# A change to a kernel

A Trainium2 kernel in Tile. Each change is traced through the code before it is run; then its result is given, and at the end why.

## The inputs

The reference program's inputs, by name, type and shape:

~~~text
L0_attn_hidden_states: float32 [16, 512, 256]
L0_attn_W_in: float32 [256, 1024]
L0_attn_conv_w: float32 [4, 512]
L0_attn_conv_b: float32 [512]
L0_attn_W_x: float32 [512, 48]
L0_attn_W_dt: float32 [16, 512]
L0_attn_b_dt: float32 [512]
L0_attn_A_log: float32 [512, 16]
L0_attn_D: float32 [512]
L0_attn_W_out: float32 [512, 256]
L0_ffn_w_gate: float32 [704, 256]
L0_ffn_w_up: float32 [704, 256]
L0_ffn_w_down: float32 [256, 704]
L1_attn_Wq: float32 [256, 256]
L1_attn_bq: float32 [256]
L1_attn_Wk: float32 [256, 256]
L1_attn_bk: float32 [256]
L1_attn_Wv: float32 [256, 256]
L1_attn_bv: float32 [256]
L1_attn_Wo: float32 [256, 256]
L1_attn_bo: float32 [256]
L1_ffn_base_w: float32 [256, 256]
L1_ffn_base_b: float32 [256]
L1_ffn_lora_A: float32 [256, 8]
L1_ffn_lora_B: float32 [8, 8, 256]
L1_ffn_router_w: float32 [8, 256]
L1_ffn_router_b: float32 [8]
~~~

## The kernel

This version passes the check below. Parts that the changes do not touch are left out, as marked.

~~~python
from contextlib import ExitStack
import concourse.bass as bass
import concourse.tile as tile
from concourse import mybir
from concourse._compat import with_exitstack
from concourse.masks import make_identity
F32 = mybir.dt.float32
BF16 = mybir.dt.bfloat16
AF = mybir.ActivationFunctionType
ALU = mybir.AluOpType
AX = mybir.AxisListType
PSUM = bass.MemoryType.PSUM
P = 128
NB, SEQ, D = 16, 512, 256
NC4 = SEQ // P
KD = D // P
DFF = 704
KF = 6
BLK = 16
DI = 512
NDC = DI // P
NS = 16
DTR = 16
DCONV = 4
NH, HD = 16, 16
NE, NR = 8, 8
NX = NE * NR + 1
EPS = 1e-5
MASKED = -1e30
# ... lines 30 to 61 left out
):
    nc = tc.nc
    const = ctx.enter_context(tc.tile_pool(name="const", bufs=1))
    lnp = ctx.enter_context(tc.tile_pool(name="ln", bufs=2))
    ident = const.tile([P, P], F32, name="ident")
    make_identity(nc, ident)
    ones = const.tile([1, P], F32, name="ones")
    nc.gpsimd.memset(ones, 1.0)
    eps = const.tile([P, 1], F32, name="eps")
    nc.gpsimd.memset(eps, EPS)
    xs = []
    for b in range(NB):
        xb = const.tile([P, NC4, D], F32, name=f"x{b}", tag=f"x{b}")
        xs.append(xb)
    def load_x(b):
        nc.sync.dma_start(out=xs[b], in_=hidden[b].rearrange("(c p) d -> p c d", p=P))
    def store_x(b):
        nc.sync.dma_start(out=out[b].rearrange("(c p) d -> p c d", p=P), in_=xs[b])
    def layernorm(b):
        x = xs[b]
        st = lnp.tile([P, NC4, 6], F32, name="st", tag="st")
        mv = lnp.tile([P, NC4, 2], F32, name="mv", tag="mv")
# ... lines 84 to 86 left out
        sd = lnp.tile([P, NC4], F32, name="sd", tag="sd")
        nc.scalar.activation(sd, mv[:, :, 1], AF.Sqrt, bias=eps)
        rs = lnp.tile([P, NC4], F32, name="rs", tag="rs")
        nc.vector.reciprocal(rs, sd)
        xh = lnp.tile([P, NC4, D], F32, name="xh", tag="xh")
        for c in range(NC4):
# ... lines 93 to 95 left out
            )
        return xh
    def transpose_seq(xh, dst, psum_pool, tag):
        for k in range(KD):
            pt = psum_pool.tile([P, SEQ], F32, name="pt", tag=tag)
            for c in range(NC4):
                nc.tensor.transpose(
                    pt[:, c * P : (c + 1) * P], xh[:, c, k * P : (k + 1) * P], ident
                )
            nc.scalar.copy(dst[:, k, :], pt)
    BIG = float(2 ** 22)
    def quantise(pool, src, dst, n):
# ... lines 108 to 110 left out
        ns = pool.tile([P, nb], F32, name="ns", tag="q_ns")
        nc.vector.tensor_reduce(
            ns, s3, axis=AX.X, op=ALU.max, apply_absolute_value=True
        )
        nc.vector.tensor_scalar(ns, ns, -1.0 / 6.0, -1e-12, op0=ALU.mult, op1=ALU.min)
        ri = pool.tile([P, nb], F32, name="ri", tag="q_ri")
        nc.vector.reciprocal(ri, ns)
        nc.vector.tensor_scalar(ri, ri, 2.0 ** -24 - 1.0, None, op0=ALU.mult)
        v = pool.tile([P, n], F32, name="v", tag="q_v")
# ... lines 120 to 123 left out
        c = pool.tile([P, n], F32, name="c", tag="q_c")
# ... lines 125 to 131 left out
    def ffn_weights(wpool):
        wgT = wpool.tile([P, KD, DFF], F32, name="wgT")
        wuT = wpool.tile([P, KD, DFF], F32, name="wuT")
        wdT = wpool.tile([P, KF, D], F32, name="wdT")
        with tc.tile_pool(name="wq", bufs=1) as wq, tc.tile_pool(
            name="wq_ps", bufs=2, space=PSUM
        ) as wps:
            nfull = DFF // P
            rest = DFF - nfull * P
            for src, dst in ((w_gate, wgT), (w_up, wuT)):
                raw = wq.tile([P, KF, D], F32, name="raw", tag="raw", bufs=2)
# ... lines 143 to 148 left out
                q = wq.tile([P, KF, D], F32, name="q", tag="q", bufs=2)
# ... lines 150 to 154 left out
                for k in range(KD):
                    for c0, c1 in ((0, 4), (4, KF)):
                        pt = wps.tile([P, 4, P], F32, name="pt", tag="pt")
                        for c in range(c0, c1):
                            nc.tensor.transpose(
                                pt[:, c - c0, :], q[:, c, k * P : (k + 1) * P], ident
                            )
# ... lines 162 to 166 left out
            raw = wq.tile([P, KD, DFF], F32, name="rawd", tag="raw", bufs=2)
            nc.sync.dma_start(out=raw, in_=w_down.rearrange("(c p) k -> p c k", p=P))
            q = wq.tile([P, KD, DFF], F32, name="qd", tag="q", bufs=2)
# ... lines 170 to 174 left out
            for f in range(KF):
                fw = min(P, DFF - f * P)
                pt = wps.tile([P, 4, P], F32, name="pt", tag="pt")
                for c in range(KD):
                    nc.tensor.transpose(
                        pt[:fw, c, :], q[:, c, f * P : f * P + fw], ident
                    )
                nc.scalar.copy(
                    wdT[:fw, f, :].rearrange("p (c m) -> p c m", c=KD), pt[:fw, :KD, :]
                )
        return wgT, wuT, wdT
    def ffn_phase(weights, first):
        wgT, wuT, wdT = weights
        HF = DFF // 2
        with tc.tile_pool(name="f", bufs=2) as fp, tc.tile_pool(
            name="f_ps", bufs=2, space=PSUM
        ) as ps:
            xTs, hs, hqs = {}, {}, {}
            def make_x(b):
                xh = layernorm(b)
                xq = fp.tile([P, NC4, D], F32, name="xq", tag="xq")
                yield from quantise(
                    fp, xh.rearrange("p c d -> p (c d)"),
                    xq.rearrange("p c d -> p (c d)"), NC4 * D,
                )
                yield
                xT = fp.tile([P, KD, SEQ], F32, name="xT", tag="xT")
                transpose_seq(xq, xT, ps, "tr")
                xTs[b] = xT
            def make_h(b, pair, j):
                xT, h = xTs[b], hs[b, pair]
                c = pair * 2 + j
                for half in range(2):
                    cols = slice(half * HF, (half + 1) * HF)
                    g = ps.tile([P, HF], F32, name="g", tag="g")
                    u = ps.tile([P, HF], F32, name="u", tag="u")
                    for dst, w in ((g, wgT), (u, wuT)):
                        for k in range(KD):
                            nc.tensor.matmul(
                                dst, lhsT=xT[:, k, c * P : (c + 1) * P],
                                rhs=w[:, k, cols], start=(k == 0), stop=(k == KD - 1),
                            )
                    sl = fp.tile([P, HF], F32, name="sl", tag="sl", bufs=3)
                    nc.scalar.activation(sl, g, AF.Silu)
                    nc.vector.tensor_tensor(h[:, j, cols], sl, u, op=ALU.mult)
            def quantise_h(b, pair):
                h = hs.pop((b, pair))
                hq = fp.tile([P, 2, DFF], F32, name="hq", tag="hq")
                hqs[b, pair] = hq
                yield from quantise(
                    fp, h.rearrange("p c f -> p (c f)"),
                    hq.rearrange("p c f -> p (c f)"), 2 * DFF,
                )
            def make_o(b, pair, j):
                hq = hqs[b, pair]
                c = pair * 2 + j
                hT = fp.tile([P, KF, P], F32, name="hT", tag="hT")
                for f0, f1 in ((0, 4), (4, KF)):
                    pt = ps.tile([P, 4, P], F32, name="pt", tag="tr")
                    for f in range(f0, f1):
                        fw = min(P, DFF - f * P)
                        nc.tensor.transpose(
                            pt[:fw, f - f0, :], hq[:, j, f * P : f * P + fw], ident
                        )
# ... lines 239 to 243 left out
                o = ps.tile([P, D], F32, name="o", tag="o")
                for f in range(KF):
                    fw = min(P, DFF - f * P)
                    nc.tensor.matmul(
                        o, lhsT=hT[:fw, f, :], rhs=wdT[:fw, f, :],
                        start=(f == 0), stop=(f == KF - 1),
# ... lines 250 to 257 left out
            for _ in make_x(0):
                pass
            units = [(b, pair) for b in range(NB) for pair in range(2)]
            ahead = iter(())
            for n in range(len(units) + 2):
                H = units[n] if n < len(units) else None
                Q = units[n - 1] if 0 <= n - 1 < len(units) else None
                O = units[n - 2] if n >= 2 else None
                if H and H[1] == 0:
                    if first and H[0] + 3 < NB:
                        load_x(H[0] + 3)
                    ahead = make_x(H[0] + 1) if H[0] + 1 < NB else iter(())
                quant = quantise_h(*Q) if Q else iter(())
                if H:
                    hs[H] = fp.tile([P, 2, DFF], F32, name="h", tag="h")
# ... lines 273 to 280 left out
                if O:
                    make_o(*O, 1)
                    del hqs[O]
                next(ahead, None)
    def mamba_phase():
        with tc.tile_pool(name="mw", bufs=1) as mw, tc.tile_pool(
            name="m1", bufs=1
        ) as m1, tc.tile_pool(name="m2", bufs=2) as m2, tc.tile_pool(
            name="m_y", bufs=1, space=PSUM
        ) as ps_y, tc.tile_pool(name="m_c", bufs=1, space=PSUM) as ps_c, tc.tile_pool(
            name="m_da", bufs=2, space=PSUM
        ) as ps_da, tc.tile_pool(name="m_ps", bufs=1, space=PSUM) as ps, tc.tile_pool(
            name="m_d", bufs=2, space=bass.MemoryType.DRAM
        ) as md:
            w_in = mw.tile([P, KD, 2 * DI], F32, name="w_in")
            nc.sync.dma_start(out=w_in, in_=W_in.rearrange("(k p) f -> p k f", p=P))
            PW = 80
            w_x = mw.tile([P, NDC, PW], F32, name="w_x")
# ... lines 299 to 305 left out
            w_dt = mw.tile([DTR, DI], F32, name="w_dt")
            nc.sync.dma_start(out=w_dt, in_=W_dt)
            w_out = mw.tile([P, NDC, D], F32, name="w_out")
            nc.sync.dma_start(out=w_out, in_=W_out.rearrange("(c p) f -> p c f", p=P))
            cw = mw.tile([P, NDC, DCONV], F32, name="cw")
            nc.sync.dma_start(out=cw, in_=conv_wT.rearrange("(c p) k -> p c k", p=P))
            a_neg = mw.tile([P, NDC, NS], F32, name="a_neg")
# ... lines 313 to 316 left out
            for name, src in (("cb", conv_b), ("bdt", b_dt), ("dsk", D_skip)):
                t = mw.tile([P, NDC], F32, name=name)
                nc.sync.dma_start(out=t, in_=src.rearrange("(c p) -> p c", p=P))
                vecs[name] = t
            dskd = mw.tile([P, NDC, P], F32, name="dskd")
# ... lines 322 to 326 left out
            def in_proj(xT, f):
                p = ps.tile([P, SEQ], F32, name="p", tag="mm")
                for k in range(KD):
                    nc.tensor.matmul(
                        p, lhsT=w_in[:, k, f * P : (f + 1) * P], rhs=xT[:, k, :],
                        start=(k == 0), stop=(k == KD - 1),
                    )
                return p
            def fetch_b(b, n):
                t = m2.tile([P, SEQ], F32, name="bt", tag="bt", bufs=3)
                nc.sync.dma_start(
                    out=t, in_=state[b][4][n : n + 1, :].to_broadcast([P, SEQ])
                )
                brows[b, n] = t
            def prepare(b):
                xh = layernorm(b)
                yield
                xT = m1.tile([P, KD, SEQ], F32, name="xT", tag="xT", bufs=2)
# ... lines 345 to 347 left out
                u = m1.tile([P, NDC, SEQ], F32, name="u", tag="u")
                for c in range(NDC):
                    xp = m1.tile([P, SEQ + DCONV - 1], F32, name="xp", tag="xp", bufs=2)
                    nc.gpsimd.memset(xp[:, : DCONV - 1], 0.0)
                    p = in_proj(xT, c)
                    nc.scalar.copy(xp[:, DCONV - 1 :], p)
# ... lines 354 to 369 left out
                pp = ps.tile([PW, SEQ], F32, name="pp", tag="mm")
                for c in range(NDC):
                    nc.tensor.matmul(
                        pp, lhsT=w_x[:, c, :], rhs=u[:, c, :],
                        start=(c == 0), stop=(c == NDC - 1),
                    )
                proj = m2.tile([PW, SEQ], F32, name="proj", tag="proj")
                nc.scalar.copy(proj, pp)
                bd = md.tile([NS, SEQ], F32, name="bd", tag="bd")
                nc.sync.dma_start(out=bd, in_=proj[32 : 32 + NS, :])
                yield
                dt = m2.tile([P, NDC, SEQ], F32, name="dt", tag="dt")
                dtu = m2.tile([P, NDC, SEQ], F32, name="dtu", tag="dtu")
                for c in range(NDC):
                    p = ps.tile([P, SEQ], F32, name="p", tag="mm")
                    nc.tensor.matmul(
                        p, lhsT=w_dt[:, c * P : (c + 1) * P], rhs=proj[:DTR, :],
                        start=True, stop=True,
                    )
                    bdt = vecs["bdt"][:, c : c + 1]
# ... lines 390 to 396 left out
                for c in range(NDC):
                    e = dtu[:, c, :]
                    lg = m1.tile([P, SEQ], F32, name="lg", tag="lg", bufs=2)
                    nc.scalar.activation(lg, e, AF.Ln, bias=1.0)
                    w1 = m1.tile([P, SEQ], F32, name="w1", tag="w1", bufs=2)
# ... lines 402 to 406 left out
                    )
                    nc.gpsimd.tensor_tensor(w1, e, w1, op=ALU.subtract)
                    nc.gpsimd.tensor_tensor(lg, lg, w1, op=ALU.add)
                    nc.gpsimd.tensor_tensor(dt[:, c, :], dt[:, c, :], lg, op=ALU.add)
                    nc.gpsimd.tensor_tensor(e, dt[:, c, :], u[:, c, :], op=ALU.mult)
                    if c == 1:
                        yield
                state[b] = (u, proj, dt, dtu, bd)
            zss = {}
            def gate(b):
                xT = xTs.pop(b)
                zs = m1.tile([P, NDC, SEQ], F32, name="zs", tag="zs")
                for c in range(NDC):
                    p = in_proj(xT, NDC + c)
                    nc.scalar.activation(zs[:, c, :], p, AF.Silu)
                zss[b] = zs
            def finish(b, y):
                zs = zss.pop(b)
                del state[b]
                for half in range(2):
                    cs = slice(2 * half, 2 * half + 2)
# ... lines 428 to 430 left out
                for t in range(0, NC4, 2):
                    o = ps.tile([P, 2, D], F32, name="o", tag="mm")
                    for j in range(2):
                        for c in range(NDC):
                            nc.tensor.matmul(
                                o[:, j, :], lhsT=zs[:, c, (t + j) * P : (t + j + 1) * P],
                                rhs=w_out[:, c, :], start=(c == 0), stop=(c == NDC - 1),
# ... lines 438 to 440 left out
            def c_row(b, n):
                proj = state[b][1]
                p = ps_c.tile([P, SEQ], F32, name="cp", tag="cp")
                nc.tensor.matmul(
                    p, lhsT=ident[64 : 64 + NS, 64 + n : 65 + n].to_broadcast([NS, P]),
                    rhs=proj[64 : 64 + NS, :], start=True, stop=True,
                )
                return p
            for _ in prepare(0):
                pass
            for n in range(2):
                fetch_b(0, n)
            for b in range(NB):
                ahead = prepare(b + 1) if b + 1 < NB else iter(())
                u, _, dt, dtu, _ = state[b]
                y = ps_y.tile([P, NDC, SEQ], F32, name="y", tag="y")
                for c in range(NDC):
                    nc.tensor.matmul(
                        y[:, c, :], lhsT=dskd[:, c, :], rhs=u[:, c, :], start=True, stop=False
                    )
                late = None
                def weigh(h, half, n, cp):
                    nc.vector.tensor_tensor(
                        h, h, cp.unsqueeze(1).to_broadcast([P, 2, SEQ]), op=ALU.mult
                    )
                    for j in range(2):
                        nc.tensor.matmul(
                            y[:, 2 * half + j, :], lhsT=ident, rhs=h[:, j, :],
                            start=False, stop=(n == NS - 1),
                        )
                for n in range(NS):
                    if n + 2 < NS:
                        fetch_b(b, n + 2)
                    bs = brows.pop((b, n))
                    cp = None
                    for half in range(2):
                        cs = slice(2 * half, 2 * half + 2)
                        bx = m2.tile([P, 2, SEQ], F32, name="bx", tag="bx")
                        nc.gpsimd.tensor_tensor(
                            bx, dtu[:, cs, :],
                            bs.unsqueeze(1).to_broadcast([P, 2, SEQ]), op=ALU.mult,
                        )
                        h = m2.tile([P, 2, SEQ], F32, name="h", tag="h", bufs=3)
                        for j in range(2):
                            c = 2 * half + j
                            da = ps_da.tile([P, SEQ], F32, name="da", tag="da")
# ... lines 487 to 507 left out
    def lora_weights(wpool):
        wb = wpool.tile([P, KD, D], F32, name="lw_base")
        nc.sync.dma_start(out=wb, in_=base_wT.rearrange("(k p) f -> p k f", p=P))
        wr = wpool.tile([P, KD, NE + NR], F32, name="lw_small")
# ... lines 512 to 517 left out
        lb = wpool.tile([NX, D], F32, name="lw_B")
# ... lines 519 to 523 left out
        br = wpool.tile([1, NE + NR], F32, name="lw_br")
        nc.vector.memset(br, 0.0)
        nc.sync.dma_start(out=br[:, :NE], in_=router_b.unsqueeze(0))
        return wb, wr, lb, br
    def lora_phase(weights, last):
        wb, wr, lb, br = weights
        with tc.tile_pool(name="l", bufs=2) as lp, tc.tile_pool(
            name="l_ps", bufs=2, space=PSUM
        ) as ps:
            def part_g(b):
                xh = layernorm(b)
                xT = lp.tile([P, KD, SEQ], F32, name="xT", tag="xT")
                transpose_seq(xh, xT, ps, "tr")
                sm = ps.tile([P, NC4, NE + NR], F32, name="sm", tag="sm")
                for c in range(NC4):
                    for k in range(KD):
                        nc.tensor.matmul(
                            sm[:, c, :], lhsT=xT[:, k, c * P : (c + 1) * P],
                            rhs=wr[:, k, :], start=(k == 0), stop=False,
                        )
                    nc.tensor.matmul(sm[:, c, :], lhsT=ones, rhs=br, start=False, stop=True)
                s = lp.tile([P, NC4, NE + NR], F32, name="s", tag="s")
                nc.vector.tensor_copy(s, sm)
                lg, mid = s[:, :, :NE], s[:, :, NE:]
                mx = lp.tile([P, NC4], F32, name="mx", tag="mx")
                nc.vector.tensor_reduce(mx, lg, axis=AX.X, op=ALU.max)
                ex = lp.tile([P, NC4, NE], F32, name="ex", tag="ex")
                nc.vector.tensor_tensor(
                    ex, lg, mx.unsqueeze(2).to_broadcast([P, NC4, NE]), op=ALU.subtract
                )
                nc.scalar.activation(ex, ex, AF.Exp)
                nc.vector.tensor_reduce(mx, ex, axis=AX.X, op=ALU.add)
                nc.vector.reciprocal(mx, mx)
                gt = lp.tile([P, NC4, NE], BF16, name="gt", tag="gt")
                nc.vector.tensor_tensor(
                    gt, ex, mx.unsqueeze(2).to_broadcast([P, NC4, NE]), op=ALU.mult
                )
                cb = lp.tile([P, NC4, NX], F32, name="cb", tag="cb")
                nc.gpsimd.memset(cb[:, :, NE * NR :], 1.0)
                for c in range(NC4):
                    nc.vector.tensor_tensor(
# ... lines 565 to 567 left out
                    )
                return xT, cb
            def part_o(b, xT, cb):
                pt = ps.tile([NX, SEQ], F32, name="pt", tag="ct")
                for c in range(NC4):
                    nc.tensor.transpose(
                        pt[:, c * P : (c + 1) * P], cb[:, c, :], ident
                    )
                cT = lp.tile([NX, SEQ], F32, name="cT", tag="cT")
                nc.scalar.copy(cT, pt)
                for c in range(NC4):
                    o = ps.tile([P, D], F32, name="o", tag="o")
                    tok = slice(c * P, (c + 1) * P)
                    for k in range(KD):
                        nc.tensor.matmul(
                            o, lhsT=xT[:, k, tok], rhs=wb[:, k, :], start=(k == 0), stop=False
                        )
                    nc.tensor.matmul(o, lhsT=cT[:, tok], rhs=lb, start=False, stop=True)
                    xc = xs[b][:, c, :]
                    nc.vector.scalar_tensor_tensor(
                        xc, o, 0.5, xc, op0=ALU.mult, op1=ALU.add
                    )
                if last:
                    store_x(b)
            made = part_g(0)
            for b in range(NB):
                cur = made
                if b + 1 < NB:
                    made = part_g(b + 1)
                part_o(b, *cur)
    def attn_phase():
        RS, RM = HD, HD + 1
        NJ = NH // 4
        HV = HD + 1
        VW = NH * HV + 16
        EOFF = (0, 512, 896, 1152)
        EW = 1280
        with tc.tile_pool(name="aw", bufs=1) as aw, tc.tile_pool(
            name="a", bufs=2
        ) as ap, tc.tile_pool(name="a_s", bufs=3, space=PSUM) as ps_s, tc.tile_pool(
            name="a_ps", bufs=2, space=PSUM
        ) as ps:
            wqk = []
            for name, w in (("q", Wq), ("k", Wk)):
                t = aw.tile([P, KD, NH, 32], F32, name=f"w{name}")
                nc.vector.memset(t, 0.0)
                for k in range(KD):
                    nc.sync.dma_start(
                        out=t[:, k, :, :HD],
                        in_=w[k * P : (k + 1) * P, :].rearrange("p (h e) -> p h e", e=HD),
                    )
                wqk.append(t.rearrange("p k h e -> p k (h e)"))
            wvo = []
            for name, w in (("v", Wv), ("o", Wo)):
                t = aw.tile([P, KD, D], F32, name=f"w{name}")
                nc.sync.dma_start(out=t, in_=w.rearrange("(k p) f -> p k f", p=P))
                wvo.append(t)
            bvb = aw.tile([P, D], F32, name="bvb")
            nc.sync.dma_start(out=bvb, in_=bv.unsqueeze(0).to_broadcast([P, D]))
            bob = aw.tile([P, D], F32, name="bob")
            nc.sync.dma_start(out=bob, in_=bo.unsqueeze(0).to_broadcast([P, D]))
            bq_t = aw.tile([P, NJ], F32, name="bq_t")
            nc.vector.memset(bq_t, 0.0)
            bk_t = aw.tile([P, NJ], F32, name="bk_t")
            nc.vector.memset(bk_t, 0.0)
            for bt, bias in ((bq_t, bq), (bk_t, bk)):
                src = bias.rearrange("(j i e) -> i e j", i=4, e=HD)
                for i in range(4):
                    nc.sync.dma_start(out=bt[32 * i : 32 * i + HD, :], in_=src[i])
            nc.vector.tensor_scalar(bq_t, bq_t, 0.25, None, op0=ALU.mult)
            prow = aw.tile([P, 1], F32, name="prow")
            nc.gpsimd.iota(
                prow, pattern=[[0, 1]], base=0, channel_multiplier=1,
                allow_small_or_imprecise_dtypes=True,
            )
            for i in range(1, 4):
                rows = prow[32 * i : 32 * i + 32, :]
                nc.vector.tensor_scalar(rows, rows, -32.0 * i, None, op0=ALU.add)
            is_s = aw.tile([P, 1], F32, name="is_s")
            nc.vector.tensor_scalar(is_s, prow, float(RS), None, op0=ALU.is_equal)
            neg_m = aw.tile([P, 1], F32, name="neg_m")
            nc.vector.tensor_scalar(
                neg_m, prow, float(RM), -1.0, op0=ALU.is_equal, op1=ALU.mult
            )
            nc.vector.tensor_scalar(bq_t, bq_t, is_s, None, op0=ALU.add)
            slope = aw.tile([P, NJ], F32, name="slope")
            for h in range(NH):
                i, j = h % 4, h // 4
                nc.vector.memset(
                    slope[32 * i : 32 * i + 32, j : j + 1], 2.0 ** (-8.0 / NH * (h + 1))
                )
            nc.vector.tensor_scalar(slope, slope, is_s, None, op0=ALU.mult)
            nc.vector.tensor_scalar(bk_t, bk_t, neg_m, None, op0=ALU.add)
            pos = aw.tile([P, SEQ], F32, name="pos")
            nc.gpsimd.iota(
                pos, pattern=[[1, SEQ]], base=0, channel_multiplier=0,
                allow_small_or_imprecise_dtypes=True,
            )
            kadd = aw.tile([P, NJ, SEQ], F32, name="kadd")
            for j in range(NJ):
                nc.vector.tensor_scalar(
                    kadd[:, j, :], pos, slope[:, j : j + 1], bk_t[:, j : j + 1],
                    op0=ALU.mult, op1=ALU.add,
                )
            id16 = aw.tile([P, P], BF16, name="id16")
            nc.vector.tensor_copy(id16, ident)
            mask = aw.tile([P, P], BF16, name="mask")
            nc.vector.memset(mask, 0.0)
            nc.gpsimd.affine_select(
                out=mask, in_=mask, compare_op=ALU.is_ge, fill=MASKED, base=0,
                pattern=[[-1, P]], channel_multiplier=1,
            )
            mask_k = aw.tile([P, P], BF16, name="mask_k")
            nc.vector.memset(mask_k, 0.0)
            nc.gpsimd.affine_select(
                out=mask_k, in_=mask_k, compare_op=ALU.is_ge, fill=MASKED, base=0,
                pattern=[[1, P]], channel_multiplier=-1,
            )
            mxs, vas = [], []
            for r in range(3):
                if r < 2:
                    mx = aw.tile([P, NC4, 4, 32], F32, name=f"mx{r}")
                    nc.gpsimd.memset(mx, 0.0)
                    mxs.append(mx)
                va = aw.tile([P, NC4, VW], F32, name=f"va{r}")
                nc.gpsimd.memset(va, 1.0)
                vas.append(va)
            qs, ks = {}, {}
            def project(b):
                xh = layernorm(b)
                nc.gpsimd.tensor_tensor(
                    xs[b], xs[b], bob.unsqueeze(1).to_broadcast([P, NC4, D]), op=ALU.add
                )
                xT = ap.tile([P, KD, SEQ], F32, name="xT", tag="xT")
                transpose_seq(xh, xT, ps, "mm")
                yield
                for half in range(2):
                    p = ps.tile([P, 2, D], F32, name="p", tag="mm")
                    for c in range(2):
                        t = 2 * half + c
                        for k in range(KD):
                            nc.tensor.matmul(
                                p[:, c, :], lhsT=xT[:, k, t * P : (t + 1) * P],
                                rhs=wvo[0][:, k, :], start=(k == 0), stop=(k == KD - 1),
                            )
                    dst = vas[b % 3][:, 2 * half : 2 * half + 2, : NH * HV]
                    nc.vector.tensor_tensor(
                        dst.rearrange("p c (h e) -> p c h e", e=HV)[:, :, :, :HD],
                        p.rearrange("p c (h e) -> p c h e", e=HD),
                        bvb.rearrange("p (h e) -> p h e", e=HD).unsqueeze(1).to_broadcast(
                            [P, 2, NH, HD]
                        ),
                        op=ALU.add,
                    )
                    yield
                for j in range(NJ):
                    cols = slice(j * P, (j + 1) * P)
                    p = ps.tile([P, SEQ], F32, name="p", tag="mm")
                    for k in range(KD):
                        nc.tensor.matmul(
                            p, lhsT=wqk[0][:, k, cols], rhs=xT[:, k, :],
                            start=(k == 0), stop=(k == KD - 1),
                        )
                    q = ap.tile([P, SEQ], F32, name="q", tag="q", bufs=6)
                    nc.scalar.activation(
                        q, p, AF.Identity, bias=bq_t[:, j : j + 1], scale=0.25
                    )
                    qs[b, j] = q
                    yield
                    p = ps.tile([P, SEQ], F32, name="p", tag="mm")
                    for k in range(KD):
                        nc.tensor.matmul(
                            p, lhsT=wqk[1][:, k, cols], rhs=xT[:, k, :],
                            start=(k == 0), stop=(k == KD - 1),
                        )
                    kk = ap.tile([P, SEQ], F32, name="kk", tag="kk", bufs=6)
                    nc.vector.tensor_tensor(kk, p, kadd[:, j, :], op=ALU.add)
                    ks[b, j] = kk
                    yield
            def peak_step(b, j, part, pair):
                q, k = qs[b, j], ks[b, j]
                mx = mxs[(b * NJ + j) % 2]
                s = ps_s.tile([P, 2, SEQ], F32, name="s", tag="s")
                tiles = (((0, 0), (1, P)), ((2, 0),), ((3, 0),))[part]
                for n, (t, off) in enumerate(tiles):
                    ln = (t + 1) * P
                    for i in range(2):
                        r0 = 32 * (2 * pair + i)
                        nc.tensor.matmul(
                            s[:, i, off : off + ln],
                            lhsT=q[r0 : r0 + HD + 1, t * P : (t + 1) * P],
                            rhs=k[r0 : r0 + HD + 1, :ln],
                            start=(n == 0), stop=False, skip_group_check=True,
                        )
                for i in range(2):
                    for t, off in tiles:
                        nc.tensor.matmul(
                            s[:, i, off + t * P : off + (t + 1) * P], lhsT=id16, rhs=mask,
                            start=False, stop=True, skip_group_check=True,
                        )
                for t, off in tiles:
                    nc.vector.tensor_reduce(
                        mx[:, t, 2 * pair : 2 * pair + 2, RM],
                        s[:, :, off : off + (t + 1) * P], axis=AX.X, op=ALU.max,
                    )
            def peak_rows(b, j):
                mx = mxs[(b * NJ + j) % 2]
                p = ps.tile([P, SEQ], F32, name="p", tag="mm")
                for t in range(NC4):
                    nc.tensor.transpose(
                        p[:, t * P : (t + 1) * P],
                        mx[:, t, :, :].rearrange("p i e -> p (i e)"), ident,
                    )
                q = qs[b, j]
                nc.vector.tensor_tensor(q, q, p, op=ALU.add)
            def weigh_step(b, j, part, pair, eT):
                q, k = qs[b, j], ks[b, j]
                s = ps_s.tile([P, 2, SEQ], F32, name="s", tag="s")
                chunks = ((0,), (1,), (2, 3))[part]
                e0 = EOFF[chunks[0]]
                for n, c in enumerate(chunks):
                    off = EOFF[c] - e0
                    w = SEQ - c * P
                    for i in range(2):
                        r0 = 32 * (2 * pair + i)
                        nc.tensor.matmul(
                            s[:, i, off : off + w],
                            lhsT=k[r0 : r0 + HD + 2, c * P : (c + 1) * P],
                            rhs=q[r0 : r0 + HD + 2, c * P :],
                            start=(n == 0), stop=False, skip_group_check=True,
                        )
                for i in range(2):
                    for c in chunks:
                        off = EOFF[c] - e0
                        nc.tensor.matmul(
                            s[:, i, off : off + P], lhsT=id16, rhs=mask_k,
                            start=False, stop=True, skip_group_check=True,
                        )
                w = 512 if part == 0 else 384
                nc.scalar.activation(
                    eT[:, 2 * pair : 2 * pair + 2, e0 : e0 + w], s[:, :, :w], AF.Exp
                )
            def apply_part(b, j, eT, o, chunks):
                va = vas[b % 3]
                for c in chunks:
                    for i in range(4):
                        h = 4 * j + i
                        nc.tensor.matmul(
                            o[32 * i : 32 * i + 32, c * P :],
                            lhsT=va[:, c, h * HV : h * HV + 32],
                            rhs=eT[:, i, EOFF[c] : EOFF[c] + SEQ - c * P],
                            start=(c == 0), stop=(c == NC4 - 1),
                        )
            def divide(j, o, os):
                oT = ap.tile([P, SEQ], F32, name="oT", tag="oT")
                nc.scalar.copy(oT, o)
                yield
                p = ps.tile([P, NC4, 4, 32], F32, name="p", tag="mm")
                for t in range(NC4):
                    nc.tensor.transpose(
                        p[:, t, :, :].rearrange("p i e -> p (i e)"),
                        oT[:, t * P : (t + 1) * P], ident,
                    )
                ri = ap.tile([P, NC4, 4], F32, name="ri", tag="ri")
                nc.vector.reciprocal(ri, p[:, :, :, HD])
                nc.vector.tensor_tensor(
                    os[:, :, 64 * j : 64 * j + 64].rearrange("p t (i e) -> p t i e", e=HD),
                    p[:, :, :, :HD],
                    ri.unsqueeze(3).to_broadcast([P, NC4, 4, HD]), op=ALU.mult,
                )
                yield
            def close(b, os):
                oT = ap.tile([P, KD, SEQ], F32, name="oTk", tag="oTk", bufs=1)
                for k in range(KD):
                    p = ps.tile([P, SEQ], F32, name="p", tag="mm")
                    for t in range(NC4):
                        nc.tensor.transpose(
                            p[:, t * P : (t + 1) * P], os[:, t, k * P : (k + 1) * P], ident
                        )
                    nc.scalar.copy(oT[:, k, :], p)
                    yield
                for half in range(2):
                    r = ps.tile([P, 2, D], F32, name="r", tag="mm")
                    for c in range(2):
                        t = 2 * half + c
                        for k in range(KD):
                            nc.tensor.matmul(
                                r[:, c, :], lhsT=oT[:, k, t * P : (t + 1) * P],
                                rhs=wvo[1][:, k, :], start=(k == 0), stop=(k == KD - 1),
                            )
                    xc = xs[b][:, 2 * half : 2 * half + 2, :]
                    nc.vector.tensor_tensor(xc, xc, r, op=ALU.add)
                    yield
            units = [(b, j) for b in range(NB) for j in range(NJ)]
            for _ in project(0):
                pass
            ahead = iter(())
            eTs, oss, side = {}, {}, []
            def aside(n):
                for _ in range(n):
                    while side:
                        if next(side[0], side) is side:
                            side.pop(0)
                            continue
                        break
                    else:
                        next(ahead, None)
            for u in range(len(units) + 2):
                A = units[u] if u < len(units) else None
                C = units[u - 1] if 0 <= u - 1 < len(units) else None
                Dn = units[u - 2] if u >= 2 else None
                if A and A[1] == 0:
                    for _ in ahead:
                        pass
                    ahead = project(A[0] + 1) if A[0] + 1 < NB else iter(())
                steps = [(part, pair) for part in range(3) for pair in range(2)]
                if C:
                    eTs[C] = ap.tile([P, 4, EW], F32, name="eT", tag="eT")
                if Dn:
                    if Dn[1] == 0:
                        oss[Dn[0]] = ap.tile([P, NC4, D], F32, name="os", tag="os")
                    o = ps.tile([P, SEQ], F32, name="o", tag="mm")
                    apply_part(*Dn, eTs[Dn], o, (0, 1))
                for n, (part, pair) in enumerate(steps):
                    if A:
                        peak_step(*A, part, pair)
                    if n == 0:
                        if C:
                            peak_rows(*C)
                        if Dn:
                            apply_part(*Dn, eTs[Dn], o, (2, 3))
                            side.append(divide(Dn[1], o, oss[Dn[0]]))
                            aside(1)
                            del eTs[Dn]
                            if Dn[1] == NJ - 1:
                                side.append(close(Dn[0], oss.pop(Dn[0])))
                    if C:
                        weigh_step(*C, part, pair, eTs[C])
                    if n:
                        aside(1)
            while side:
                aside(1)
    with tc.tile_pool(name="fw", bufs=1) as fw:
        weights = ffn_weights(fw)
        ffn_phase(weights, True)
        mamba_phase()
        ffn_phase(weights, False)
    lw = ctx.enter_context(tc.tile_pool(name="lw", bufs=1))
    weights = lora_weights(lw)
    lora_phase(weights, False)
    attn_phase()
    lora_phase(weights, True)
_INS = [
    "L0_attn_hidden_states",
    "L0_attn_W_in",
    "L0_attn_conv_w",
    "L0_attn_conv_b",
    "L0_attn_W_x",
    "L0_attn_W_dt",
    "L0_attn_b_dt",
    "L0_attn_A_log",
    "L0_attn_D",
# ... lines 930 to 948 left out
_TRANSPOSED = {"L0_attn_conv_w", "L1_ffn_base_w", "L1_ffn_router_w"}
_OUTS = [((NB, SEQ, D), "float32")]
def kernel(**inputs):
# ... lines 952 to 955 left out
    from concourse.bass_utils import run_bass_kernel_spmd as _run
    nc = _bacc.Bacc("TRN2", target_bir_lowering=False, num_devices=1)
    arrays, args = {}, []
    for name in _INS:
# ... lines 960 to 962 left out
        args.append(
            nc.dram_tensor(
# ... lines 965 to 967 left out
    for i, (shape, dtype) in enumerate(_OUTS):
        dt = _mybir.dt.from_np(_np.dtype(dtype))
        args.append(nc.dram_tensor(f"out_{i}_dram", shape, dt, kind="ExternalOutput").ap())
    with _tile.TileContext(nc) as tc:
        macaron_kernel(tc, *args)
    r = _run(nc, [arrays], core_ids=[0])
    got = tuple(r.results[0][f"out_{i}_dram"] for i in range(len(_OUTS)))
    return got[0]
~~~

## The check

Each version is built for the chip and then run in the instruction-level simulator with its race detector on. The run must end, and the outputs must be finite and agree with the reference within bounds. A version can fail by a data race, a semaphore race, a deadlock, NaN or inf, wrong values, a read of memory that it has not written, or a refusal by the build. The simulator fills memory that was never written with NaN and refuses most reads of bytes that still belong to an earlier tile. Tile gives a tile its slot at its first write; tiles of one tag take their slots in the order in which the code first writes them, while other ready work may be reordered; a deadlock over slots is found when the kernel is built. The race detector takes semaphore waits and drains, with what follows from them, as order. Queue order serves between TensorE's matmuls and transposes, except in the row-tile case below; on another engine it does not order a compute instruction's write after an earlier compute instruction's read, whatever the distance. It also counts as data races, when nothing orders them, two engines on one PSUM bank and 32-partition quadrant, reads included; two matmuls from different row tiles of one tiling mode into one bank and quadrant; and two Pool instructions in which different Q7 cores both read or both write the same 16 partitions, the cores being counted from each operand's start partition. A wait on an engine's compute instruction covers its earlier compute instructions. Most reads of SBUF or PSUM bytes last written under another tensor's name are refused, padding included.

## Change 1, to the kernel above

~~~diff
--- before.py
+++ after.py
@@ -600,8 +600,10 @@
         NJ = NH // 4
         HV = HD + 1
         VW = NH * HV + 16
-        EOFF = (0, 512, 896, 1152)
+        EOFF = (0, 512, 1024, 896)
         EW = 1280
+        PEAK = (((3, 0),), ((2, 0),), ((1, 0), (0, 2 * P)))
+        WEIGH = ((0,), (1,), (2, 3))
         with tc.tile_pool(name="aw", bufs=1) as aw, tc.tile_pool(
             name="a", bufs=2
         ) as ap, tc.tile_pool(name="a_s", bufs=3, space=PSUM) as ps_s, tc.tile_pool(
@@ -671,18 +673,20 @@
                 )
             id16 = aw.tile([P, P], BF16, name="id16")
             nc.vector.tensor_copy(id16, ident)
-            mask = aw.tile([P, P], BF16, name="mask")
+            mask = aw.tile([P, 2, P], BF16, name="mask")
             nc.vector.memset(mask, 0.0)
-            nc.gpsimd.affine_select(
-                out=mask, in_=mask, compare_op=ALU.is_ge, fill=MASKED, base=0,
-                pattern=[[-1, P]], channel_multiplier=1,
-            )
-            mask_k = aw.tile([P, P], BF16, name="mask_k")
+            for i in range(2):
+                nc.gpsimd.affine_select(
+                    out=mask[:, i, :], in_=mask[:, i, :], compare_op=ALU.is_ge,
+                    fill=MASKED, base=0, pattern=[[-1, P]], channel_multiplier=1,
+                )
+            mask_k = aw.tile([P, 2, P], BF16, name="mask_k")
             nc.vector.memset(mask_k, 0.0)
-            nc.gpsimd.affine_select(
-                out=mask_k, in_=mask_k, compare_op=ALU.is_ge, fill=MASKED, base=0,
-                pattern=[[1, P]], channel_multiplier=-1,
-            )
+            for i in range(2):
+                nc.gpsimd.affine_select(
+                    out=mask_k[:, i, :], in_=mask_k[:, i, :], compare_op=ALU.is_ge,
+                    fill=MASKED, base=0, pattern=[[1, P]], channel_multiplier=-1,
+                )
             mxs, vas = [], []
             for r in range(3):
                 if r < 2:
@@ -744,28 +748,31 @@
                     nc.vector.tensor_tensor(kk, p, kadd[:, j, :], op=ALU.add)
                     ks[b, j] = kk
                     yield
-            def peak_step(b, j, part, pair):
+            def peak_score(b, j, part, pair):
                 q, k = qs[b, j], ks[b, j]
-                mx = mxs[(b * NJ + j) % 2]
                 s = ps_s.tile([P, 2, SEQ], F32, name="s", tag="s")
-                tiles = (((0, 0), (1, P)), ((2, 0),), ((3, 0),))[part]
-                for n, (t, off) in enumerate(tiles):
+                for n, (t, off) in enumerate(PEAK[part]):
                     ln = (t + 1) * P
                     for i in range(2):
                         r0 = 32 * (2 * pair + i)
                         nc.tensor.matmul(
                             s[:, i, off : off + ln],
-                            lhsT=q[r0 : r0 + HD + 1, t * P : (t + 1) * P],
-                            rhs=k[r0 : r0 + HD + 1, :ln],
+                            lhsT=q[r0 : r0 + 32, t * P : (t + 1) * P],
+                            rhs=k[r0 : r0 + 32, :ln],
                             start=(n == 0), stop=False, skip_group_check=True,
                         )
+                return s
+            def peak_max(b, j, part, pair, s):
+                mx = mxs[(b * NJ + j) % 2]
+                t, off = PEAK[part][0]
+                w = len(PEAK[part]) * P
                 for i in range(2):
-                    for t, off in tiles:
-                        nc.tensor.matmul(
-                            s[:, i, off + t * P : off + (t + 1) * P], lhsT=id16, rhs=mask,
-                            start=False, stop=True, skip_group_check=True,
-                        )
-                for t, off in tiles:
+                    nc.tensor.matmul(
+                        s[:, i, off + t * P : off + t * P + w], lhsT=id16,
+                        rhs=mask.rearrange("p i e -> p (i e)")[:, :w],
+                        start=False, stop=True, skip_group_check=True,
+                    )
+                for t, off in PEAK[part]:
                     nc.vector.tensor_reduce(
                         mx[:, t, 2 * pair : 2 * pair + 2, RM],
                         s[:, :, off : off + (t + 1) * P], axis=AX.X, op=ALU.max,
@@ -780,29 +787,32 @@
                     )
                 q = qs[b, j]
                 nc.vector.tensor_tensor(q, q, p, op=ALU.add)
-            def weigh_step(b, j, part, pair, eT):
+            def weigh_score(b, j, part, pair):
                 q, k = qs[b, j], ks[b, j]
                 s = ps_s.tile([P, 2, SEQ], F32, name="s", tag="s")
-                chunks = ((0,), (1,), (2, 3))[part]
-                e0 = EOFF[chunks[0]]
-                for n, c in enumerate(chunks):
+                e0 = EOFF[WEIGH[part][-1]]
+                for n, c in enumerate(WEIGH[part]):
                     off = EOFF[c] - e0
                     w = SEQ - c * P
                     for i in range(2):
                         r0 = 32 * (2 * pair + i)
                         nc.tensor.matmul(
                             s[:, i, off : off + w],
-                            lhsT=k[r0 : r0 + HD + 2, c * P : (c + 1) * P],
-                            rhs=q[r0 : r0 + HD + 2, c * P :],
-                            start=(n == 0), stop=False, skip_group_check=True,
-                        )
+                            lhsT=k[r0 : r0 + 32, c * P : (c + 1) * P],
+                            rhs=q[r0 : r0 + 32, c * P :],
+                            start=(n == 0), stop=False,
+                            skip_group_check=True,
+                        )
+                return s
+            def weigh_exp(b, j, part, pair, s, eT):
+                e0 = EOFF[WEIGH[part][-1]]
+                w = len(WEIGH[part]) * P
                 for i in range(2):
-                    for c in chunks:
-                        off = EOFF[c] - e0
-                        nc.tensor.matmul(
-                            s[:, i, off : off + P], lhsT=id16, rhs=mask_k,
-                            start=False, stop=True, skip_group_check=True,
-                        )
+                    nc.tensor.matmul(
+                        s[:, i, :w], lhsT=id16,
+                        rhs=mask_k.rearrange("p i e -> p (i e)")[:, :w],
+                        start=False, stop=True, skip_group_check=True,
+                    )
                 w = 512 if part == 0 else 384
                 nc.scalar.activation(
                     eT[:, 2 * pair : 2 * pair + 2, e0 : e0 + w], s[:, :, :w], AF.Exp
@@ -889,20 +899,23 @@
                     o = ps.tile([P, SEQ], F32, name="o", tag="mm")
                     apply_part(*Dn, eTs[Dn], o, (0, 1))
                 for n, (part, pair) in enumerate(steps):
+                    if n == 0 and C:
+                        peak_rows(*C)
                     if A:
-                        peak_step(*A, part, pair)
-                    if n == 0:
-                        if C:
-                            peak_rows(*C)
-                        if Dn:
-                            apply_part(*Dn, eTs[Dn], o, (2, 3))
-                            side.append(divide(Dn[1], o, oss[Dn[0]]))
-                            aside(1)
-                            del eTs[Dn]
-                            if Dn[1] == NJ - 1:
-                                side.append(close(Dn[0], oss.pop(Dn[0])))
+                        sp = peak_score(*A, part, pair)
                     if C:
-                        weigh_step(*C, part, pair, eTs[C])
+                        sw = weigh_score(*C, part, 1 - pair)
+                    if A:
+                        peak_max(*A, part, pair, sp)
+                    if C:
+                        weigh_exp(*C, part, 1 - pair, sw, eTs[C])
+                    if n == 0 and Dn:
+                        apply_part(*Dn, eTs[Dn], o, (2, 3))
+                        side.append(divide(Dn[1], o, oss[Dn[0]]))
+                        aside(1)
+                        del eTs[Dn]
+                        if Dn[1] == NJ - 1:
+                            side.append(close(Dn[0], oss.pop(Dn[0])))
                     if n:
                         aside(1)
             while side:
~~~

### Trace

1. Hunks in order.
 - Constants: `EOFF` becomes (0, 512, 1024, 896), and `PEAK` and `WEIGH` are new.
 - `mask` and `mask_k` grow from [P, P] to [P, 2, P] bf16, filled by two `affine_select` calls each.
 - `peak_step` splits into `peak_score` and `peak_max`. The contraction goes from 17 rows to 32, with one mask matmul per bank.
 - `weigh_step` splits into `weigh_score` and `weigh_exp`, from 18 rows to 32.
 - Unit loop: `peak_rows` comes first, then both scores, then both consumers. The weigh side uses `1 - pair`. `apply_part(..., (2, 3))` and the first `aside(1)` move behind `weigh_exp`. Tags touched: "s" (3 slots of 2 banks), "mm" (2 slots of 1 bank), "eT".

2. Space. Does SBUF still hold the attention phase? Bytes per partition, small tiles rounded up to 32:
 - const: 512 + 512 + 32 + 16×4096 = 66592.
 - ln: 2×(96 + 32 + 32 + 32 + 4096) = 8576.
 - lw, printed tiles: 2048 + 128 + 1024 + 64 = 3264.
 - aw: 8192 (wq, wk) + 4096 (wv, wo) + 2048 (bvb, bob) + 192 (six small tiles) + 2048 (pos) + 8192 (kadd) + 256 (id16) + 1024 (both masks) + 4096 (mx) + 3×4608 (va) = 43968.
 - a: 8192 (xT) + 12288 (q) + 12288 (kk) + 4096 (oT) + 128 (ri) + 40960 (eT) + 8192 (os) + 4096 (oTk) = 90240.

 The sum is 212640. The Trainium skill's SBUF page gives about 208 KiB usable. The growth is 512 bytes and only about 200 remain. Parts of `lora_weights` and `layernorm` are left out, so a hidden tile could use that up. The printed tiles fit, but narrowly. PSUM is 3×2 + 2 = 8 banks, as before.

3. Masks. Who writes `mask[:, 1, :]`? `nc.vector.memset(mask, 0.0)` covers all 256 columns, then i = 0 and i = 1 select disjoint halves, each with the old pattern. Both start at partition 0, so core k meets only its own 16 partitions. `rearrange("p i e -> p (i e)")[:, :w]` is contiguous, with w at most 256. Both operands are bf16 in SBUF, which is legal.

4. Wider contraction: do rows 17 to 31 of each group add anything wrong? `wqk` is memset to 0 and loaded only in `:HD`, so the projected rows 16..31 are 0.
 - q: bias `bq_t` is 0 there except `is_s` at row 16, giving 1. Rows 17..31 are 0.
 - k: row 16 is slope·pos, row 17 is `neg_m` = -1, and rows 18..31 have slope 0 and bias 0.

 In `peak_score`, row 17 contributes 0 × -1 = 0, provided that q has not yet been through `peak_rows`. `peak_rows(*C)` for this unit comes one trip later. It adds the transpose of `mx`, which was memset to 0 and written only in column RM = 17, so rows 18..31 remain 0. Every row was written by the full [P, SEQ] activation or add, so no NaN enters.

5. Peak layout by hand.
 - part 0: t = 3, ln = 512, columns 0:512; the mask goes to 384:512.
 - part 1: t = 2, columns 0:384; the mask goes to 256:384.
 - part 2: n = 0 is t = 1 at 0:256 with start, and n = 1 is t = 0 at 256:384 without start. The mask has w = 256 from 0 + 128, so 128:384, which is t = 1's diagonal 128:256 followed by t = 0's 256:384.

 Does the start clear lose anything? It happens once per bank before any other write. The second matmul finds clear bits and overwrites, and the mask finds set bits and adds. The reduces read 0:256 and 256:384, all of it written.

6. Weigh layout.
 - part 0: e0 = 0, columns 0:512, mask 0:128.
 - part 1: e0 = 512, columns 0:384, mask 0:128.
 - part 2: e0 = `EOFF[3]` = 896; c = 2 has off 128, columns 128:384 with start; c = 3 has off 0, columns 0:128. Mask 0:256 hits c = 3's diagonal at 0:128 and c = 2's at 128:256.

 The Exp stores 896:1280, and EW is 1280. `apply_part` reads c = 2 at 1024:1280 and c = 3 at 896:1024, which matches. `1 - pair` still visits all six combinations, so eT is complete before the next trip reads it.

7. Row tiles. With pair = 0, sp uses rows 0 and 32 into its two banks, and sw uses 64 and 96 into two other banks. `s[:, i]` is exactly 2 KiB, so no two row tiles share a bank. In part 2 both matmuls of one i have the same r0. The mask matmul spans all 128 rows, so it is of another tiling mode. The tensor engine page has matmuls starting and completing in program order. Before a slot is rewritten from another row tile, the reduce or Exp that waited on the mask matmul must have ended, and that wait covers the earlier scores.

8. Slots of "s". First writes run sp0, sw0, sp1, sw1 against three slots. sw1 needs only a slot freed by sp0's reduce or sw0's Exp, both written earlier in the code. Two tiles are open at once against three slots, so no cycle is seen.

9. Slots of "mm". In a middle trip `o` takes one, `peak_rows` takes the other and its add frees it. No `aside` runs between the first `apply_part` and the second, so nothing else asks before `divide` copies `o`. Had a `close` been pending at side[0]? Each trip with a `Dn` gives six asides, and divide plus close take 2 + 4 in the trip where both are queued, so the list is drained.

10. Early trip u = 1: `project(1)` reaches q(1,2) at n = 3, the seventh q in six slots, while q(0,0) is still read at n = 4 and 5. Those readers need only "s" slots and eT, not the "mm" bank held by the waiting activation, so they can be scheduled and release q(0,0). The asides at n ≥ 1 still follow that step's weigh work.

11. eT: the unit C tile is now first written before `apply_part(*Dn, ..., (2, 3))`. It takes the slot of unit u - 3, whose last read was in trip u - 1. Dn's tile sits in the other slot. The last trips with A or C absent use only their own guarded names: `sp` under `if A`, `sw` under `if C`.

12. Moved `peak_rows`: it reads the `mx` finished in the previous trip, while A writes the other parity. Its q add precedes `weigh_score`, which needs it.

13. Weighing: the riskiest new access is the merged mask write over two blocks, closed by `w = len(PEAK[part]) * P` with the offsets (0, 2P), and by EOFF[3] = 896 preceding 1024. The residual risk is the narrow SBUF margin and the unseen tiles. A pass is forecast.

Verdict before the run: it passes the check (chance of passing: 84 in 100).

### Result

The version passed the check. It also gave the right result on a Trainium2 chip.

## Why change 1 passed

A near version produced NaN or inf:

~~~text
NonfiniteError: dt.float32@s_19527_set:[[1024, 128], [1, 1024]]_acted has 10 nonfinite elements, 0.00762939453125%
~~~

From that version to this one:

~~~diff
--- before.py
+++ after.py
@@ -681,4 +681,11 @@
                     fill=MASKED, base=0, pattern=[[-1, P]], channel_multiplier=1,
                 )
+            mask_k = aw.tile([P, 2, P], BF16, name="mask_k")
+            nc.vector.memset(mask_k, 0.0)
+            for i in range(2):
+                nc.gpsimd.affine_select(
+                    out=mask_k[:, i, :], in_=mask_k[:, i, :], compare_op=ALU.is_ge,
+                    fill=MASKED, base=0, pattern=[[1, P]], channel_multiplier=-1,
+                )
             mxs, vas = [], []
             for r in range(3):
@@ -794,5 +801,5 @@
                             lhsT=k[r0 : r0 + 32, c * P : (c + 1) * P],
                             rhs=q[r0 : r0 + 32, c * P :],
-                            start=(n == 0), stop=(n == len(WEIGH[part]) - 1),
+                            start=(n == 0), stop=False,
                             skip_group_check=True,
                         )
@@ -800,14 +807,15 @@
             def weigh_exp(b, j, part, pair, s, eT):
                 e0 = EOFF[WEIGH[part][-1]]
+                w = len(WEIGH[part]) * P
+                for i in range(2):
+                    nc.tensor.matmul(
+                        s[:, i, :w], lhsT=id16,
+                        rhs=mask_k.rearrange("p i e -> p (i e)")[:, :w],
+                        start=False, stop=True, skip_group_check=True,
+                    )
                 w = 512 if part == 0 else 384
                 nc.scalar.activation(
                     eT[:, 2 * pair : 2 * pair + 2, e0 : e0 + w], s[:, :, :w], AF.Exp
                 )
-                for c in WEIGH[part]:
-                    d = eT[:, 2 * pair : 2 * pair + 2, EOFF[c] : EOFF[c] + P]
-                    nc.gpsimd.affine_select(
-                        out=d, in_=d, compare_op=ALU.is_ge, fill=0.0, base=0,
-                        pattern=[[0, 2], [1, P]], channel_multiplier=-1,
-                    )
             def apply_part(b, j, eT, o, chunks):
                 va = vas[b % 3]
~~~

The place that could most easily have broken is the Exp over the diagonal blocks. Key row 16 carries `slope`·`pos`, and `peak_rows` subtracts a maximum taken over causal keys only. A later key p against query e therefore enters Exp with slope·(p − e) plus a content difference. Head 0 has slope 2^-0.5 ≈ 0.7071, and 0.7071 × 127 ≈ 89.8. That is above about 88.7, where fp32 exp overflows; this limit is arithmetic, not from a skill page.

The passing version adds `mask_k` (`fill=MASKED`, -1e30) to `s[:, i, :w]` with a matmul before `AF.Exp`, so these elements become 0.

The near version ran Exp on unmasked scores and zeroed them afterwards by `affine_select` with `fill=0.0`. Its message names an `_acted` result of a tile `s`, 128 by 1024, with 10 nonfinite elements. 1024 per partition is 2 × 512, which fits only `part` 0. That this was head 0's pair is likely; the message does not say so. The check refuses an inf even on the way. Whether the later fill would have hidden it on a chip is not run.

The trace in hindsight. The forecast was right. Step 6 decided it: masks at 0:128 and 0:256 cover the diagonals of parts 0, 1 and 2. The gap is that no step asked how large a later key's score can be, so the trace never says why the mask must precede Exp; 0.7071 × 127 ≈ 89.8 was there to compute. Step 2's sum recounts to 212640, leaving only about 200 bytes. It rested partly on left-out lines of `layernorm` and `lora_weights`, and the pass settles that the build found room. Steps 8 to 10 on slots are likewise settled by the completed build, and step 7's row tiles by the race detector and the right result on the chip.

To carry over. When a causal mask on attention scores with a positional slope is moved or merged, check that it is added before Exp. If it is not, compute slope times the largest key-to-query distance inside the diagonal block against the fp32 exp limit, since the subtracted maximum covers only causal keys.
